# A change to a kernel

A Trainium2 kernel in raw Bass. Each change is traced through the code before it is run; then its result is given, and at the end why.

## The inputs

From the reference program:

~~~python
kernel_name = 'mk_adj_preln_d2_adj_r2_8ea906'
~~~

The reference program's inputs, by name, type and shape:

~~~text
x: float32 [2048, 256]
adj: int32 [2048, 2048]
L0_gnn_W_self: float32 [256, 256]
L0_gnn_b_self: float32 [256]
L0_gnn_W_nb: float32 [256, 256]
L0_gnn_b_nb: float32 [256]
L0_gnn_W_comb: float32 [512, 256]
L0_gnn_b_comb: float32 [256]
L1_gnn_in_W: float32 [256, 256]
L1_gnn_in_b: float32 [256]
L1_gnn_out_W: float32 [256, 256]
L1_gnn_out_b: float32 [256]
L1_gnn_r_W: float32 [256, 768]
L1_gnn_r_b: float32 [256]
L1_gnn_z_W: float32 [256, 768]
L1_gnn_z_b: float32 [256]
L1_gnn_h_W: float32 [256, 768]
L1_gnn_h_b: float32 [256]
L1_gnn_o1_W: float32 [256, 256]
L1_gnn_o1_b: float32 [256]
L1_gnn_o2_W: float32 [256, 256]
L1_gnn_o2_b: float32 [256]
~~~

## The kernel

This version passes the check below. Parts that the changes do not touch are left out, as marked.

~~~python
import concourse.bass as bass
from concourse import mybir
from contextlib import ExitStack
FP32 = mybir.dt.float32
FP16 = mybir.dt.float16
BF16 = mybir.dt.bfloat16
INT32 = mybir.dt.int32
ALU = mybir.AluOpType
ACT = mybir.ActivationFunctionType
P = 128
N = 2048
D = 256
NT = N // P
FT = D // P
NB = 4
BN = N // NB
BT = BN // P
GATES = 3 * D
KG = 6
STEPS = 5
HALF = NT // 2
M1, M2, M3, M4, M5, M6, M7 = range(7)
PLAIN = (M1, M6, M5, M2, M7, M3, M4)
EARLY = (M1, M2, M6, M5, M7, M3, M4)
LATE = (M1, M5, M2, M6, M3, M7, M4)
GATE = (M1, M5, M6, M2, M7, M3, M4)
FIRST = -2
LOADS = (M1, M6, M5, M2, M7, M3, M4)
SLOTS = 6
PARTS, AT_U2, AT_U3 = 9, 3, 9
ORDER = (0, 2, 1, 3)
LEAVES = ("L11", "L22", "L12", "L21")
SCALE = 2.0 ** 11
EPS = 1e-5
RING = 3
LEAD = 3
C_ID, C_ONE, C_END = 0, P, 2 * P
STAGE_AT = [8, 13, 14]
H2_BANKS = [6, 6, 6, 4]
H2_AT = 12
HIGH_AT = [1, 4, 8]
LOW_AT = [2, 5, 9]
TURN_AT = [4, 7, 10, 12]
WARM = 10
def graph_net(nc, x, adj, w_in, w_out, wg_t, w0_t, w_comb, w_o, cols, b_comb, o2_b, consts, out):
    ctx = ExitStack()
    with ctx:
        def sb(name, shape, dt):
            return ctx.enter_context(nc.sbuf_tensor(name, shape, dt))
        def sem(name):
            return ctx.enter_context(nc.semaphore(name))
        fused_d = nc.dram_tensor("fused_d", [P, 4, GATES], FP32, kind="Internal").ap()
        x1_d = nc.dram_tensor("x1_d", [P, NT, D], FP32, kind="Internal").ap()
        quad_d = nc.dram_tensor("quad_d", [2, 2, 7, P, HALF, BN], FP16, kind="Internal").ap()
        KB = 1024
# ... lines 56 to 58 left out
        def at(name, offset, shape, dt):
            return nc.alloc_sbuf_tensor_at(name, shape, dt, offset=slab_at + offset)
        A = at("A", 0, [P, NB, NT, BN], FP16)
        AT = at("AT", 64 * KB, [P, NB, NT, BN], FP16)
        SN = at("SN", 128 * KB, [P, NT, 2, D], FP16)
        work = at("work", 144 * KB, [P, 16384], mybir.dt.uint8)
        WG = at("WG", 160 * KB, [P, KG, GATES], FP32)
        ST = at("ST", 178 * KB, [P, FT, N], FP32)
        H = at("H", 194 * KB, [P, FT, BN], FP32)
        DR = at("DR", 198 * KB, [P, N], FP16)
# ... lines 69 to 72 left out
        LF = at("LF", 32 * KB, [P, 7, HALF, 2, P], FP16)
# ... lines 74 to 83 left out
        XS = at("XS", 152 * KB, [P, 4, BN], FP32)
# ... lines 85 to 94 left out
        TT = at("TT", 0, [P, 2, 2, BN], FP32)
        wo = at("wo", 8 * KB, [P, 2, 2 * D], FP32)
        ob = at("ob", 12 * KB, [P, D], FP32)
        cst = sb("cst", [P, C_END], FP32)
        id16 = sb("id16", [P, P], FP16)
        col = sb("col", [P, 16], FP32)
        gcol = sb("gcol", [P, 2, 6], FP32)
# ... lines 102 to 115 left out
        W12 = wflat[:, 3072:4096].rearrange("p (k n) -> p k n", k=4)
        bias0 = wflat[:, 4096:4096 + D]
        u_tmp = wflat[:, 4096 + D:4096 + 2 * D]
        mask = DR[:, :].rearrange("p (r n) -> p r n", r=4)
# ... lines 120 to 122 left out
        Hf = H[:, :, :].rearrange("p k n -> p (k n)")
        one_col = cst[:, C_ONE:C_ONE + P]
        late = [A[:, c, 8:16, :].rearrange("p t n -> p (t n)").bitcast(FP32) for c in range(4)]
        wgR = [late[w][:, 0:2 * GATES].rearrange("p (k n) -> p k n", k=2) for w in range(2)]
        b_combR = late[0][:, 2 * GATES:2 * GATES + D]
        ioR = late[2][:, 0:4 * D].rearrange("p (w j f) -> p w j f", w=2, j=2)
        w0R = late[2][:, 4 * D:8 * D].rearrange("p (j n) -> p j n", j=2)
        wcR = late[3][:, 0:4 * D].rearrange("p (j n) -> p j n", j=4)
        L0 = late[3][:, 4 * D:4 * D + 4 * P].rearrange("p (k r) -> p k r", k=4)
        h32 = AT[:, 1, :, :].rearrange("p t n -> p (t n)").bitcast(FP32).rearrange("p (t d) -> p t d", t=NT)
        scaled = AT[:, 2, :, :].rearrange("p t n -> p (t n)").bitcast(FP32)[:, 0:4 * GATES].rearrange(
            "p (w j n) -> p w j n", w=2, j=2)
        fusedS = AT[:, 3, :, :].rearrange("p t n -> p (t n)").bitcast(FP32)[:, 0:4 * GATES].rearrange(
            "p (k n) -> p k n", k=4)
        bank = [ctx.enter_context(nc.psum_tensor(f"bank{i}", [P, 512], FP32)) for i in range(8)]
        gate_bank = bank[4:8]
        ld_c, ld_w0, ld_o = sem("ld_c"), sem("ld_w0"), sem("ld_o")
        ld_w = [sem(f"ld_w_{w}") for w in ("in", "out")]
        ld_x = [sem(f"ld_x{i}") for i in range(2)]
        ld_ring = [sem(f"ld_ring{i}") for i in range(RING)]
        st_fused, st_x1, st_out = sem("st_fused"), sem("st_x1"), sem("st_out")
        id16_ready = sem("id16_ready")
        left_ready = sem("left_ready")
        fused_ready = sem("fused_ready")
        fused_out = sem("fused_out")
        w12_out = sem("w12_out")
        setup_done = sem("setup_done")
        w12_sum, gsum, gcol_out = sem("w12_sum"), sem("gsum"), sem("gcol_out")
        warm = sem("warm")
        var_ready, sqrt_ready = sem("var_ready"), sem("sqrt_ready")
        h_ready = sem("h_ready")
        h_hi, h_lo = sem("h_hi"), sem("h_lo")
        hT_ready, hT_act, hT_dve = sem("hT_ready"), sem("hT_act"), sem("hT_dve")
        conv = sem("conv")
        tr_ready = sem("tr_ready")
        at_act, at_dve = sem("at_act"), sem("at_dve")
        mask_ready, mask_used = sem("mask_ready"), sem("mask_used")
        agg_act, agg_dve = sem("agg_act"), sem("agg_dve")
        rdeg_ready = sem("rdeg_ready")
# ... lines 162 to 187 left out
        def quad(m, c, half):
            return m[:, c, :, :].rearrange("p (u h q) n -> p u h (q n)", u=2, h=2)[:, :, half, :]
        def half_banks(g):
            return bank[4 * (g % 2):4 * (g % 2) + 4]
        def x_of(n):
            return (X11, X12, X21, X22) if n >= 0 else first_X[n - FIRST]
        def xt_of(n):
            return (XT2, XT3, XT4) if n >= 0 else first_XT[n - FIRST]
        def xs_of(n):
            return XS if n >= 0 else first_XS
        def rt_of(n):
            return (RT2 if n >= 0 else first_RT2), RT3, RT4
        def bufs_of(n):
            return gate_buf if n >= 0 else first_gate
        def gate_place(n, j, op):
            return (LATE if n == FIRST + 1 and j == 0 else GATE).index(op)
        def place(n, x, op):
            return (EARLY if n % 2 == 0 and x == 0 else PLAIN).index(op)
        def act_place(n, x, what):
            return (("m1", "c11", "m5") if n % 2 == 0 and x == 0 else ("m1", "m5", "c11")).index(what)
        def leaf_tiles(p):
            return [(f, BT * (2 * p + h) + q) for f in range(2) for h in range(2) for q in range(BT)]
        @block.sync
        def _(sp):
            x_v = x.rearrange("(t p) d -> p t d", p=P)
            for w, w_half in enumerate((w_in, w_out)):
                sp.dma_start(ioR[:, w], w_half.rearrange("(j p) f -> p j f", p=P)).then_inc(ld_w[w], 16)
                sp.dma_start(wgR[w],
                             wg_t[w * D:w * D + D, :].rearrange("(k p) n -> p k n", p=P)).then_inc(ld_w[w], 16)
            for h in range(2):
                sp.dma_start(xs[:, 8 * h:8 * h + 8, :], x_v[:, 8 * h:8 * h + 8, :]).then_inc(ld_x[h], 16)
            sp.dma_start(w0R, w0_t.rearrange("(j p) n -> p j n", p=P)).then_inc(ld_w0, 16)
            sp.dma_start(wcR, w_comb.rearrange("(j p) n -> p j n", p=P)).then_inc(ld_w0, 16)
            adj_v = adj.rearrange("(b h r p) (c w) -> b c h p r w", b=NB, h=2, r=2, p=P, c=4)
            for k in range(2 * 4 * NB):
                b, c, h = k // 8, k // 2 % 4, k % 2
                if k >= RING:
                    sp.wait_ge(conv, 2 * (k - RING + 1))
# ... lines 226 to 234 left out
            for y, m in ((0, AT), (1, A)):
                for i, (op, c, half) in enumerate(((M5, 1, 0), (M6, 1, 1), (M7, 0, 0), (M4, 0, 1))):
                    sp.wait_ge(quad_sum, 4 * y + i + 1)
                    sp.dma_start(quad_d[y, 0, op].rearrange("p (u q) n -> p u (q n)", u=2),
                                 quad(m, c, half)).then_inc(sums_out[y], 16)
            sp.wait_ge(st_fused, 16)
            sp.wait_ge(sums_out[0], 16 * 4)
            own_v = [wg_t[2 * D + w * P:2 * D + w * P + P, :].rearrange("p (j f c) -> p j f c", j=3, f=2)
                     for w in range(2)]
            fused_v = fused_d.rearrange("p (w k) (j f c) -> p w j k f c", w=2, j=3, f=2)
# ... lines 245 to 248 left out
            for y, m in ((0, AT), (1, A)):
                for i, op in enumerate((M5, M6, M7, M4)):
                    o = spare[i][:, :, :] if i < 2 else quad(m, 2, i - 2)
                    sp.wait_ge(quad_sum, 8 + 4 * y + i + 1)
# ... lines 253 to 273 left out
            out_v = out.rearrange("(t p) d -> p t d", p=P)
            for b in range(NB):
                sp.wait_ge(o2_dve, 2 * (b + 1))
                sp.dma_start(out_v[:, BT * b:BT * b + BT, :], res[:, BT * b:BT * b + BT, :]).then_inc(st_out, 16)
            sp.wait_ge(st_out, 16 * NB)
        @block.gpsimd
        def _(pool):
            pool.wait_ge(ld_c, 48)
            for w in range(2):
                pool.wait_ge(ld_w[w], 32)
                for j in range(2):
                    nc.gpsimd.tensor_scalar(scaled[:, w, j, :], wgR[w][:, j, :], col[:, 2 * w + j:2 * w + j + 1], None,
                                            ALU.mult).then_inc(gsum, 1)
                pool.wait_ge(gsum, 3 * w + 2)
                nc.gpsimd.tensor_tensor(scaled[:, w, 0, :], scaled[:, w, 0, :], scaled[:, w, 1, :],
                                        ALU.add).then_inc(gsum, 1)
            pool.wait_ge(fused_out, 8)
            pool.dma_start(fused_d, fusedS).then_inc(st_fused, 16)
            for b in range(NB):
                pool.wait_ge(x1_ready, BT * (b + 1))
                pool.dma_start(x1_d[:, BT * b:BT * b + BT, :], xs[:, BT * b:BT * b + BT, :]).then_inc(st_x1, 16)
        @block.tensor
        def _(pe):
            ident = cst[:, C_ID:C_ID + P]
            def mm(o, l, r, start, stop, again=False):
                return pe.matmul(o, l, r, start=start, stop=stop, skip_group_check=again)
            pe.wait_ge(warm, 2)
            for e in range(WARM):
                mm(bank[7][:, :], idle16[:, 0:P], idle16[:, :], True, True)
            for e in range(4):
                w, f = e // 2, e % 2
                if f == 0:
                    pe.wait_ge(ld_w[w], 32)
                if e >= 2:
                    pe.wait_ge(fused_out, 2 * (e - 1))
                for part, (lo, hi) in enumerate(((0, 512), (512, GATES))):
                    for j in range(2):
                        last = mm(bank[4 + 2 * (e % 2) + part][:, 0:hi - lo], ioR[:, w, j, f * P:f * P + P],
                                  wgR[w][:, j, lo:hi], j == 0, j == 1)
                    last.then_inc(fused_ready, 1)
            def turn_h(b):
                pe.wait_ge(h_ready, b + 1)
                if b == 0:
                    pe.wait_ge(gcol_out, 1)
                else:
                    pe.wait_ge(hT_act, b)
                    pe.wait_ge(hT_dve, b)
                for f in range(FT):
                    for q in range(BT):
                        last = pe.transpose(bank[6 + f][:, q * P:q * P + P],
                                            h32[:, BT * b + q, f * P:f * P + P], ident)
                last.then_inc(hT_ready, 1)
            pe.wait_ge(ld_c, 48)
            pe.wait_ge(ld_w0, 32)
            for w in range(2):
                for i in range(2):
                    for j in range(2):
                        last = mm(bank[w][:, i * D:i * D + D], w0R[:, j, w * D + i * P:w * D + i * P + P],
                                  wcR[:, 2 * w + j, :], j == 0, j == 1)
            last.then_inc(w12_sum, 1)
            def biases():
                pe.wait_ge(left_ready, 1)
                pe.wait_ge(fused_out, 8)
                for j in range(4):
                    mm(bank[7][:, 0:D], L0[:, j, :], wcR[:, j, :], j == 0, False)
                mm(bank[7][:, 0:D], cst[0:1, C_ONE:C_ONE + P], b_combR[0:1, :], False, True)
                pe.wait_ge(gsum, 6)
                for w in range(2):
                    for t in range(6):
                        last = mm(bank[6][:, 6 * w + t:6 * w + t + 1], scaled[:, w, 0, t * P:t * P + P],
                                  cst[:, C_ONE:C_ONE + 1], True, True)
                last.then_inc(setup_done, 1)
            def turn_adj(i):
                b, m = i // NT, i % NT
                pe.wait_ge(conv, 4 * (4 * b + m // 4 + 1))
                if i == 0:
                    pe.wait_ge(id16_ready, 1)
                    pe.wait_ge(fused_out, 8)
                if i >= 3:
                    if i % 2 == 1:
                        pe.wait_ge(at_act, (i - 3) // 2 + 1)
                    else:
                        pe.wait_ge(at_dve, (i - 3) // 2 + 1)
                o = bank[3 + (i + 1) % 3][:, 0:256].bitcast(FP16)
                for q in range(BT):
                    last = pe.transpose(o[:, q * P:q * P + P], A[:, m // BT, BT * b + q, m % BT * P:m % BT * P + P], id16[:, :])
                last.then_inc(tr_ready, 1)
            def mean_sum(i):
                b, m = i // NT, i % NT
                pe.wait_ge(mask_ready, i + 1)
                if m % BT == 0 and b == 0:
                    pe.wait_ge(h_hi, m // BT + 1)
                    pe.wait_ge(h_lo, m // BT + 1)
                if m == 0 and b == 0:
                    pe.wait_ge(w12_out, 1)
                if m == 0 and b > 0:
                    pe.wait_ge(agg_act, b)
                    pe.wait_ge(agg_dve, b)
                    pe.wait_ge(rdeg_ready, b)
                mk = mask[:, i % 4, :]
                for s in range(2):
                    for f in range(FT):
                        mm(bank[f][:, :], hi_lo[:, m, s, f * P:f * P + P], mk, m == 0 and s == 0,
                           m == NT - 1 and s == 1)
                for q in range(BT):
                    last = pe.matmul(bank[2][:, BT * b + q:BT * b + q + 1], mk[:, q * P:q * P + P],
                                     one16[:, 0:1], start=(i == 0 and q == 0), stop=(m == NT - 1),
                                     skip_group_check=True)
                last.then_inc(mask_used, 1)
            def dense(b, half):
                if b == 0:
# ... lines 385 to 389 left out
                for q in (2 * half, 2 * half + 1):
# ... lines 391 to 393 left out
                    for f in range(FT):
                        mm(bank[6 + q % 2][:, 0:D], ST[:, f, n0:n0 + P], W12[:, f, :], f == 0, f == 1)
                pe.wait_ge(agg_act, b + 1)
                pe.wait_ge(agg_dve, b + 1)
                for q in (2 * half, 2 * half + 1):
                    o = bank[6 + q % 2]
                    for f in range(FT):
                        last = mm(o[:, D:2 * D], H[:, f, q * P:q * P + P], W12[:, 2 + f, :], f == 0, f == 1)
                    last.then_inc(dense_ready, 1)
            def turn_h2(b):
                pe.wait_ge(h2_ready, b + 1)
                pair = H2_BANKS[b]
                for f in range(FT):
                    for q in range(BT):
                        last = pe.transpose(bank[pair + f][:, q * P:q * P + P], h2[:, q, f * P:f * P + P], ident)
                last.then_inc(h2T_ready, 1)
            for i in range(LEAD):
                turn_adj(i)
            biases()
            for i in range(NT * NB):
                mean_sum(i)
                if i in TURN_AT:
                    turn_h(TURN_AT.index(i))
                if i % NT == H2_AT and i > NT:
                    turn_h2(i // NT - 1)
                if i + LEAD < NT * NB:
                    turn_adj(i + LEAD)
                if i % NT == NT - 1:
                    dense(i // NT, 0)
                if i % NT == 1 and i > NT:
                    dense(i // NT - 1, 1)
            def spread(b, m0, m1):
                def node_tile(m, first, end):
                    for s in range(2):
                        for f in range(FT):
                            l = SN[:, m, s, f * P:f * P + P]
                            start, stop = first and s == 0, end and s == 1
                            mm(half_banks(b)[f][:, :], l, AT[:, b, m, :], start, stop)
                            last = mm(half_banks(b)[2 + f][:, :], l, A[:, b, m, :], start, stop)
                    return last
                node_tile(m0, m0 == 0, False)
                if m0 + 1 < min(m1, NT - 1):
                    with pe.Fori(m0 + 1, min(m1, NT - 1)) as m:
                        node_tile(m, False, False)
                if m1 == NT:
                    last = node_tile(NT - 1, False, True)
                    return last
            def spread_degrees(w):
                for t in range(NT):
                    last = mm(gate_bank[t // BT][:, (t % BT) * P:(t % BT) * P + P], one16[:, :],
                              diag[:, w, t, :], True, True)
                    if t % BT == BT - 1:
                        last.then_inc(deg_ready, 1)
            def leaf(p, op, o):
                f, h = {"L11": (0, 0), "L12": (0, 1), "L22": (1, 1), "L21": (1, 0)}[op]
                for q in range(BT):
                    n0 = (2 * p + h) * BN + q * P
                    last = pe.transpose(o[:, q * P:q * P + P], ST[:, f, n0:n0 + P], ident)
                last.then_inc(leaf_ready, 1)
            def product(n, x, op, o, k0, k1):
                k = 14 * n + 7 * x + LOADS.index(op)
                b = slot[k % SLOTS]
                if k0 == 0:
                    pe.wait_ge(ld_slot[k % SLOTS], 16 * (k // SLOTS + 1))
                for t in range(k0, k1):
                    for h in range(2):
                        last = mm(o[:, :], LF[:, op, t, h, :], b[:, t, :],
                                  t == 0 and h == 0 and op in (M1, M5, M6),
                                  t == HALF - 1 and h == 1, True)
                if k1 == HALF:
                    last.then_inc(prod_ready, 1)
            def products(n, x):
                s, p = n // 2, n % 2
# ... lines 467 to 470 left out
                def second_uses(op):
                    if op == M2:
                        pe.wait_ge(prod_act, 3 * done + act_place(n, x, "m1") + 1)
                    if op == M7:
                        pe.wait_ge(prod_dve, 5 * done + 1)
                    if op == M3:
                        pe.wait_ge(prod_act, 3 * done + act_place(n, x, "m5") + 1)
                    if op == M4:
                        pe.wait_ge(prod_dve, 5 * done + 2)
# ... lines 480 to 512 left out
            def gate_group(n, j, last_step):
# ... lines 514 to 526 left out
                else:
                    third = {M1: r_state[:, 0, :], M2: r_state[:, 3, :], M3: r_state[:, 2, :],
                             M4: rt4[:, :], M5: r_state[:, 1, :], M6: rt2[:, :], M7: rt3[:, :]}
                def part(op, o, alone=False):
                    for k in range(FT):
                        mm(o[:, :], W7[:, op, j, k, :], right[op][:, k, :],
                           k == 0 and (alone or op in (M1, M5, M6)), False, True)
                    mm(o[:, :], W7[:, op, j, 2, :], third[op], False, True, True).then_inc(part_ready, 1)
                def turn_fresh():
                    if j == 0 and p == 1 and not last_step:
                        other = half_banks(g - 1)
                        pe.wait_ge(node_ready, 4 * u)
                        for e in range(4):
                            leaf(0, LEAVES[e], other[e])
# ... lines 541 to 645 left out
            def out1(b):
# ... lines 647 to 653 left out
                for o in range(2):
                    for f in range(FT):
                        last = mm(bank[2 * (b % 2) + o][:, :], wo[:, f, o * P:o * P + P],
                                  ST[:, f, b * BN:b * BN + BN], f == 0, f == 1)
                    last.then_inc(o1_ready, 1)
            def out2(b):
                pe.wait_ge(o1_act, 2 * (b + 1))
                if b == 0:
                    pe.wait_ge(value_ready, 24 * STEPS)
                if b >= 2:
                    pe.wait_ge(o2_dve, 2 * (b - 1))
                for q in range(BT):
                    for o in range(2):
                        last = mm(gate_bank[2 * (b % 2) + q // 2][:, (q % 2) * D:(q % 2) * D + D],
                                  TT[:, b % 2, o, q * P:q * P + P], wo[:, o, D:2 * D], o == 0, o == 1)
                    if q % 2 == 1:
                        last.then_inc(o2_ready, 1)
            out1(0)
            for b in range(NB):
# ... lines 673 to 676 left out
        def _(act):
            def copy(o, i, scale=1.0, **kw):
                return nc.scalar.activation(o, i, ACT.Copy, scale=scale, **kw)
            act.dma_start(cst[:, :], consts).then_inc(ld_c, 16)
            act.dma_start(col[:, :], cols).then_inc(ld_c, 16)
            act.dma_start(b_combR[0:1, :], b_comb).then_inc(ld_c, 16)
            def convert(k, r):
                b, c, h = k // 8, k // 2 % 4, k % 2
                if r == 0:
                    act.wait_ge(ld_ring[k % RING], 16 * (k // RING + 1))
                if k == 16:
                    act.wait_ge(setup_done, 1)
                    act.wait_ge(st_fused, 16)
                t = BT * b + 2 * h + r
                copy(A[:, c, t, :], ring[:, k % RING, r, :],
                     accum_out=degA[:, t, c:c + 1]).then_inc(conv, 1)
            def move_adj(i):
                b, m = i // NT, i % NT
                act.wait_ge(tr_ready, i + 1)
                if i == NT:
                    act.wait_ge(hT_ready, NB)
                    act.wait_ge(h_lo, 4)
                if i == 3 * NT:
                    act.wait_ge(st_fused, 16)
                copy(AT[:, b, m, :], bank[3 + (i + 1) % 3][:, 0:256].bitcast(FP16),
                     accum_out=degT[:, m, b:b + 1]).then_inc(at_act, 1)
            act.wait_ge(warm, 2)
            nc.scalar.activation(nrm[:, 2, 0:1], nrm[:, 3, 0:1], ACT.Sqrt)
            for e in range(4):
                for part, (lo, hi) in enumerate(((0, 512), (512, GATES))):
                    act.wait_ge(fused_ready, 2 * e + part + 1)
                    copy(fusedS[:, e, lo:hi], bank[4 + 2 * (e % 2) + part][:, 0:hi - lo],
                         1.0 / SCALE).then_inc(fused_out, 1)
            act.wait_ge(var_ready, 1)
            nc.scalar.activation(nrm[:, 1, :], nrm[:, 0, :], ACT.Sqrt).then_inc(sqrt_ready, 1)
            for k in range(2):
                for r in range(2):
                    convert(k, r)
            def high(q):
                act.wait_ge(h_ready, q + 1)
                nc.scalar.activation(hi_lo[:, BT * q:BT * q + BT, 0, :], h32[:, BT * q:BT * q + BT, :],
                                     ACT.Relu).then_inc(h_hi, 1)
            def move_h(q):
                act.wait_ge(hT_ready, q + 1)
                nc.scalar.activation(ST[:, 0, q * BN:q * BN + BN], bank[6][:, :], ACT.Relu,
                                     scale=1.0 / SCALE).then_inc(hT_act, 1)
            def combined():
                act.wait_ge(setup_done, 1)
                copy(gcol[:, :, :].rearrange("p w t -> p (w t)"), bank[6][:, 0:12])
                copy(bias0, bank[7][:, 0:D]).then_inc(gcol_out, 1)
            high(0)
            act.wait_ge(w12_sum, 1)
            for w in range(2):
                ins = copy(W12[:, 2 * w:2 * w + 2, :].rearrange("p k n -> p (k n)"), bank[w][:, :])
            ins.then_inc(w12_out, 1)
            def block_end(b):
                def sums():
                    act.wait_ge(mask_used, NT * (b + 1))
                    if b > 0:
                        act.wait_ge(h2T_ready, b)
                        act.wait_ge(sn_lo, b)
                    copy(H[:, 0, :], bank[0][:, :], 1.0 / SCALE).then_inc(agg_act, 1)
                def root():
                    act.wait_ge(var_ready, b + 2)
                    nc.scalar.activation(nrm[:, 1, 0:BT], nrm[:, 0, 0:BT], ACT.Sqrt).then_inc(sqrt_ready, 1)
                def state():
                    act.wait_ge(h2_ready, b + 1)
                    act.wait_ge(st_x1, 16 * (b + 1))
                    copy(SN[:, BT * b:BT * b + BT, 0, :], h2, SCALE).then_inc(sn_hi, 1)
                def turned():
                    act.wait_ge(h2T_ready, b + 1)
                    copy(ST[:, 0, b * BN:b * BN + BN], bank[H2_BANKS[b]][:, :]).then_inc(s_act, 1)
                return sums, root, state, turned
            for i in range(NT * NB):
                k = 2 * (i // 4 + 1) + i % 4 // 2
                if i == 0:
                    move_adj(0)
                if k < 8 * NB:
                    convert(k, i % 2)
                if i % NT == 0 and i:
                    block_end(i // NT - 1)[0]()
                if i % 2 == 0 and i:
                    move_adj(i)
                if i in HIGH_AT:
                    high(HIGH_AT.index(i) + 1)
                if i == LEAD:
                    combined()
                if i - LEAD in TURN_AT:
                    move_h(TURN_AT.index(i - LEAD))
                if i >= NT and i % NT in STAGE_AT:
                    block_end(i // NT - 1)[1 + STAGE_AT.index(i % NT)]()
            sums, root, state, turned = block_end(NB - 1)
            for stage in (sums, root, state, turned):
                stage()
            def out_pq(b):
                act.wait_ge(agg_done, b + 1)
                for f in range(FT):
                    copy(first_X[b // 2][b % 2][:, f, :], half_banks(b)[f][:, :]).then_inc(pq_act, 1)
            def leaf_first(i, order, banks):
                p, k0 = i % 2, BT * (i % 2)
                for op in order:
                    at_op = LEAVES.index(op)
                    act.wait_ge(leaf_ready, 4 * i + at_op + 1)
                    act.wait_ge(leaf_lo, 7 * i)
                    o = banks[op][:, :].rearrange("p (q n) -> p q n", q=BT)
                    copy(fresh[op][:, :, :], o).then_inc(leaf_act, 1)
                    copy(LF[:, (M1, M4, M2)[at_op], k0:k0 + BT, 0, :], o, SCALE).then_inc(leaf_hi, 1)
            def leaf_sums(i):
                k0 = BT * (i % 2)
                for count, op, m in ((2, "S2", M6), (1, "S1", M5), (3, "S3", M7), (4, "S4", M3)):
                    act.wait_ge(leaf_sum, 4 * i + count)
                    copy(LF[:, m, k0:k0 + BT, 0, :], fresh[op][:, :, :], SCALE).then_inc(leaf_hi, 1)
            def products(n, x):
                g = 5 * n + x
# ... lines 791 to 795 left out
                def take(what):
                    op, o, i = {"m1": (M1, m1, a), "m5": (M5, m5, c), "c11": (M2, x1f[:, 0, :], a)}[what]
                    act.wait_ge(prod_ready, base + place(n, x, op) + 1)
                    if what == "m5" and x == 1:
                        act.wait_ge(node_ready, 4 * (n - FIRST))
                    copy(o, i[:, :]).then_inc(prod_act, 1)
                if n % 2 == 0 and x == 0:
                    i = 2 * (n // 2) + 1
# ... lines 804 to 814 left out
            def gate_group(n, j, last_step):
# ... lines 816 to 821 left out
                act.wait_ge(part_ready, 7 * done + gate_place(n, j, M1) + 1)
                copy(m1_buf[:, g % 2, :], a[:, :]).then_inc(part_act, 1)
                act.wait_ge(part_ready, 7 * done + gate_place(n, j, M5) + 1)
                if n == FIRST and j == 1:
                    act.wait_ge(sums_out[4], 16 * 4)
                copy(buf[:, 2, :], c[:, :]).then_inc(part_act, 1)
                fresh_here = j == 0 and p == 1 and not last_step
                if fresh_here:
# ... lines 830 to 858 left out
        def _(dve):
            v = nc.vector
            chain = [0]
            def link(ins):
                chain[0] += 1
                ins.then_inc(dve_chain, 1)
                dve.wait_ge(dve_chain, chain[0])
            def row_stats(tiles, base):
                for t in tiles:
                    if base == 0 and len(tiles) == NT and t % 8 == 0:
                        dve.wait_ge(ld_x[t // 8], 16)
                    ins = v.bn_stats(stat[:, t - base, :], xs[:, t, :])
                link(ins)
            def variance(tiles, base):
                for t in tiles:
                    ins = v.bn_aggr(mv[:, t - base, :], stat[:, t - base, :])
                link(ins)
                n = len(tiles)
                v.tensor_scalar(nrm[:, 0, 0:n], mv[:, 0:n, 1], EPS, None, ALU.add).then_inc(var_ready, 1)
# ... lines 878 to 880 left out
            link(v.tensor_copy(id16[:, :], cst[:, C_ID:C_ID + P]))
            v.tensor_copy(one16[:, :], cst[:, C_ONE:C_ONE + P]).then_inc(id16_ready, 1)
            for j in range(4):
                ins = v.tensor_scalar(L0[:, j, :], one_col, col[:, 4 + j:5 + j], None, ALU.mult)
            ins.then_inc(left_ready, 1)
            row_stats(range(NT), 0)
            variance(range(NT), 0)
            def newton(n, count):
                dve.wait_ge(sqrt_ready, count)
                ve, rt, sc, rs = (nrm[:, j, 0:n] for j in range(4))
                link(v.reciprocal(sc, rt))
                link(v.tensor_tensor(sc, sc, ve, ALU.mult))
                link(v.tensor_tensor(sc, sc, rt, ALU.add))
                link(v.tensor_scalar(sc, sc, 0.5, None, ALU.mult))
                link(v.reciprocal(rs, sc))
                return rs
            rs = newton(NT, 1)
            link(v.tensor_scalar(rs, rs, SCALE, None, ALU.mult))
            def normal(q):
                for t in range(BT * q, BT * q + BT):
                    ins = v.tensor_scalar(h32[:, t, :], xs[:, t, :], mv[:, t, 0:1], nrm[:, 3, t:t + 1],
                                          ALU.subtract, ALU.mult)
                ins.then_inc(h_ready, 1)
            def low(q):
                dve.wait_ge(h_ready, q + 1)
                dve.wait_ge(h_hi, q + 1)
                v.scalar_tensor_tensor(out=hi_lo[:, BT * q:BT * q + BT, 1, :], in0=h32[:, BT * q:BT * q + BT, :],
                                       scalar=0.0, in1=hi_lo[:, BT * q:BT * q + BT, 0, :],
                                       op0=ALU.max, op1=ALU.subtract).then_inc(h_lo, 1)
            def turned_h(q):
                dve.wait_ge(hT_ready, q + 1)
                v.tensor_scalar(ST[:, 1, q * BN:q * BN + BN], bank[7][:, :], 0.0, 1.0 / SCALE,
                                ALU.max, ALU.mult).then_inc(hT_dve, 1)
# ... lines 914 to 916 left out
            def move_adj(i):
                b, m = i // NT, i % NT
                dve.wait_ge(tr_ready, i + 1)
                if i == 3 * NT + 1:
                    dve.wait_ge(st_fused, 16)
                v.tensor_scalar(AT[:, b, m, :], bank[3 + (i + 1) % 3][:, 0:256].bitcast(FP16), 1.0, None, ALU.mult,
                                ALU.add, accum_out=degT[:, m, b:b + 1]).then_inc(at_dve, 1)
            def make_mask(i):
                b, m = i // NT, i % NT
                if i % 2 == 0:
                    dve.wait_ge(at_act, i // 2 + 1)
                else:
                    dve.wait_ge(at_dve, i // 2 + 1)
                if i >= 4:
                    dve.wait_ge(mask_used, i - 3)
                v.tensor_scalar(mask[:, i % 4, :], AT[:, b, m, :], 0.0, None, ALU.is_gt).then_inc(mask_ready, 1)
            def sums(b):
                dve.wait_ge(mask_used, NT * (b + 1))
                if b > 0:
                    dve.wait_ge(h2T_ready, b)
                    dve.wait_ge(sn_hi, b)
                v.tensor_scalar(H[:, 1, :], bank[1][:, :], 1.0 / SCALE, None, ALU.mult).then_inc(agg_dve, 1)
                tiles = slice(BT * b, BT * b + BT)
                v.tensor_scalar(rdeg[:, tiles], bank[2][:, tiles], 1.0, None, ALU.max).then_inc(rdeg_ready, 1)
                dve.wait_ge(rdeg_ready, b + 1)
                link(v.reciprocal(rdeg[:, tiles], rdeg[:, tiles]))
            def residual(b, half):
                for q in (2 * half, 2 * half + 1):
                    t = BT * b + q
                    o = bank[6 + q % 2]
                    u = u_tmp[:, :]
                    dve.wait_ge(dense_ready, t + 1)
                    link(v.scalar_tensor_tensor(out=u, in0=o[:, D:2 * D], scalar=rdeg[:, t:t + 1], in1=bias0,
                                                op0=ALU.mult, op1=ALU.add))
                    link(v.tensor_tensor(u, u, o[:, 0:D], ALU.add))
                    v.scalar_tensor_tensor(out=xs[:, t, :], in0=u, scalar=0.0, in1=xs[:, t, :],
                                           op0=ALU.max, op1=ALU.add).then_inc(x1_ready, 1)
                    dve.wait_ge(x1_ready, t + 1)
            def normed(b, q0, q1):
                dve.wait_ge(dense_ready, BT * (b + 1))
                for q in range(q0, q1):
                    ins = v.tensor_scalar(h2[:, q, :], xs[:, BT * b + q, :], mv[:, q, 0:1], nrm[:, 3, q:q + 1],
                                          ALU.subtract, ALU.mult)
                if q1 == BT:
                    link(ins)
                    v.tensor_scalar(Hf, Hf, 0.0, None, ALU.max).then_inc(h2_ready, 1)
            def state(b):
                dve.wait_ge(sn_hi, b + 1)
                tiles = slice(BT * b, BT * b + BT)
                v.scalar_tensor_tensor(out=SN[:, tiles, 1, :], in0=h2, scalar=SCALE, in1=SN[:, tiles, 0, :],
                                       op0=ALU.mult, op1=ALU.subtract).then_inc(sn_lo, 1)
            def turned(b):
                dve.wait_ge(h2T_ready, b + 1)
                v.tensor_copy(ST[:, 1, b * BN:b * BN + BN], bank[H2_BANKS[b] + 1][:, :]).then_inc(s_dve, 1)
# ... lines 971 to 1014 left out
            def out_degrees(w, dst):
                for b in range(NB):
                    dve.wait_ge(deg_ready, NB * w + b + 1)
                    v.tensor_copy(dst[:, b * BN:b * BN + BN], gate_bank[b][:, :]).then_inc(deg_out, 1)
# ... lines 1019 to 1024 left out
            def out_pq(b):
                dve.wait_ge(agg_done, b + 1)
                for f in range(FT):
                    v.tensor_copy(first_X[b // 2][2 + b % 2][:, f, :], half_banks(b)[2 + f][:, :]).then_inc(pq_dve, 1)
            def leaf_sums(i, l21):
                l21 = l21[:, :].rearrange("p (q n) -> p q n", q=BT)
                l11, l12, l22, s2 = (fresh[op][:, :, :] for op in ("L11", "L12", "L22", "S2"))
                dve.wait_ge(leaf_ready, 4 * i + 4)
                dve.wait_ge(leaf_lo, 7 * i + 3)
                v.tensor_tensor(l22, l21, l22, ALU.add).then_inc(leaf_sum, 1)
                dve.wait_ge(leaf_sum, 4 * i + 1)
                v.tensor_tensor(s2, l22, l11, ALU.subtract).then_inc(leaf_sum, 1)
                dve.wait_ge(leaf_sum, 4 * i + 2)
                v.tensor_tensor(l11, l11, l21, ALU.subtract).then_inc(leaf_sum, 1)
                v.tensor_tensor(l12, l12, s2, ALU.subtract).then_inc(leaf_sum, 1)
            SPLITS = (("L11", M1), ("L22", M4), ("L12", M2), ("S2", M6), ("S1", M5), ("S3", M7), ("S4", M3))
            def leaf_low(i, first, end):
                k0 = BT * (i % 2)
                for e in range(first, end):
                    op, m = SPLITS[e]
                    dve.wait_ge(leaf_hi, 7 * i + e + 1)
                    if e < 3:
                        dve.wait_ge(leaf_act, 3 * i + e + 1)
                    else:
                        dve.wait_ge(leaf_sum, 4 * i + (2, 1, 3, 4)[e - 3])
                    v.scalar_tensor_tensor(out=LF[:, m, k0:k0 + BT, 1, :], in0=fresh[op][:, :, :], scalar=SCALE,
                                           in1=LF[:, m, k0:k0 + BT, 0, :], op0=ALU.mult,
                                           op1=ALU.subtract).then_inc(leaf_lo, 1)
            def quad_sums(p, x):
                m = (AT, A)[x]
                b11, b12, b21, b22 = (quad(m, 2 * p + c, h) for c, h in ((0, 0), (1, 0), (0, 1), (1, 1)))
                t1, t2 = (b12, b22) if p == 0 else (spare[0][:, :, :], spare[1][:, :, :])
                done = 8 * p + 4 * x
                v.tensor_tensor(t1, b12, b11, ALU.subtract).then_inc(quad_sum, 1)
                dve.wait_ge(quad_sum, done + 1)
                v.tensor_tensor(t2, b22, t1, ALU.subtract).then_inc(quad_sum, 1)
                dve.wait_ge(quad_sum, done + 2)
                v.tensor_tensor(b11, t2, b11, ALU.subtract).then_inc(quad_sum, 1)
                v.tensor_tensor(b21, b21, t2, ALU.subtract).then_inc(quad_sum, 1)
            def first_change(n):
                x11, x12, x21, x22 = x_of(n)
                v.tensor_tensor(x12[:, :, :], x12[:, :, :], x11[:, :, :], ALU.subtract).then_inc(x_ready, 1)
            def first_sums(n):
                u = n - FIRST
                x11, x12, x21, x22 = x_of(n)
                xt2, xt3, xt4 = xt_of(n)
                dve.wait_ge(x_ready, 4 * u + 1)
                v.tensor_tensor(xt2[:, :, :], x22[:, :, :], x12[:, :, :], ALU.subtract).then_inc(x_ready, 1)
                dve.wait_ge(x_ready, 4 * u + 2)
                v.tensor_tensor(xt3[:, :, :], xt2[:, :, :], x11[:, :, :], ALU.subtract).then_inc(x_ready, 1)
                v.tensor_tensor(xt4[:, :, :], x21[:, :, :], xt2[:, :, :], ALU.subtract).then_inc(x_ready, 1)
# ... lines 1076 to 1082 left out
                def taken(what):
                    dve.wait_ge(prod_act, 3 * done + act_place(n, x, what) + 1)
# ... lines 1085 to 1109 left out
            def squash_wait(n, j, i):
                dve.wait_ge(squashed, 12 * (n - FIRST) + 4 * j + i + 1)
            def state_of(n, tile):
                f, h = ((0, 0), (0, 1), (1, 1), (1, 0))[tile]
                c0 = (2 * (n % 2) + h) * BN
                return ST[:, f, c0:c0 + BN]
            def four_sums(ready, base, t1, t2, t3, t4, b11, b12, b21, b22):
                v.tensor_tensor(t1, b12, b11, ALU.subtract).then_inc(ready, 1)
                dve.wait_ge(ready, base + 1)
                v.tensor_tensor(t2, b22, t1, ALU.subtract).then_inc(ready, 1)
                dve.wait_ge(ready, base + 2)
                v.tensor_tensor(t3, t2, b11, ALU.subtract).then_inc(ready, 1)
                v.tensor_tensor(t4, b21, t2, ALU.subtract).then_inc(ready, 1)
            def own_sums(n):
                xs_, u = xs_of(n), n - FIRST
                if u >= 2:
                    dve.wait_ge(node_ready, 4 * (u - 1))
                four_sums(own_ready, 4 * u, xs_[:, 0, :], xs_[:, 1, :], xs_[:, 2, :], xs_[:, 3, :],
                          state_of(n, 0), state_of(n, 1), state_of(n, 3), state_of(n, 2))
            def reset_sums(n):
                b, u = bufs_of(n)[0], n - FIRST
                rt2, rt3, rt4 = rt_of(n)
                dve.wait_ge(rs2_ready, 4 * u + 4)
                four_sums(reset_ready, 4 * u, b[:, 1, :], rt2[:, :], rt3[:, :], rt4[:, :],
                          b[:, 0, :], b[:, 1, :], b[:, 3, :], b[:, 2, :])
            def reset_times_state(n, first, end):
                for i in range(first, end):
                    squash_wait(n, 0, i)
                    o = bufs_of(n)[0][:, ORDER[i], :]
                    v.tensor_tensor(o, o, state_of(n, ORDER[i]), ALU.mult).then_inc(rs2_ready, 1)
            def keep(n):
                u = n - FIRST
                dve.wait_ge(part_ready, 7 * (3 * u + 1) + 7)
                dve.wait_ge(rs2_ready, 4 * u + 4)
                for i in range(4):
                    squash_wait(n, 1, i)
                    s = state_of(n, ORDER[i])
                    v.scalar_tensor_tensor(out=s, in0=bufs_of(n)[1][:, ORDER[i], :], scalar=1.0, in1=s,
                                           op0=ALU.subtract, op1=ALU.mult).then_inc(kept_ready, 1)
            def renew(n, i):
                u = n - FIRST
                squash_wait(n, 2, i)
                o, s = bufs_of(n)[2][:, ORDER[i], :], state_of(n, ORDER[i])
                v.tensor_tensor(o, o, bufs_of(n)[1][:, ORDER[i], :], ALU.mult).then_inc(moved, 1)
                dve.wait_ge(moved, 4 * u + i + 1)
                dve.wait_ge(kept_ready, 4 * u + i + 1)
                v.tensor_tensor(s, o, s, ALU.subtract).then_inc(node_ready, 1)
# ... lines 1157 to 1168 left out
                def step(ins):
                    parts[0] += 1
                    ins.then_inc(part_dve, 1)
                def own_wait():
                    dve.wait_ge(part_dve, parts[0])
                def add_bias(o, i, f, nodes):
                    t = 2 * j + f
                    step(v.scalar_tensor_tensor(out=o, in0=degA_all[:, nodes], scalar=gcol[:, 0, t:t + 1],
                                                in1=i, op0=ALU.mult, op1=ALU.add))
                    own_wait()
                    return v.scalar_tensor_tensor(out=o, in0=degT_all[:, nodes], scalar=gcol[:, 1, t:t + 1],
                                                  in1=o, op0=ALU.mult, op1=ALU.add)
                def ready(op):
                    dve.wait_ge(part_ready, 7 * done + gate_place(n, j, op) + 1)
                def products_of(op):
                    return {M2: a, M3: c, M4: d if late else b, M6: b, M7: b}[op][:, :]
# ... lines 1185 to 1301 left out
def kernel(**inputs):
# ... lines 1303 to 1327 left out
    args = [nc.dram_tensor(f"in_{k}", v.shape, mybir.dt.from_np(v.dtype), kind="ExternalInput").ap()
            for k, v in arrays.items()]
    out = nc.dram_tensor("out", (N, D), FP32, kind="ExternalOutput").ap()
# ... lines 1331 to 1334 left out
~~~

## The check

Each version is built for the chip and then run in the instruction-level simulator with its race detector on. The run must end, and the outputs must be finite and agree with the reference within bounds. A version can fail by a data race, a semaphore race, a deadlock, NaN or inf, wrong values, a read of memory that it has not written, or a refusal by the build. The simulator fills memory that was never written with NaN and refuses most reads of bytes that still belong to an earlier tile.

## Change 1, to the kernel above

~~~diff
--- before.py
+++ after.py
@@ -138,6 +138,7 @@
         gate_bank = bank[4:8]
         ld_c, ld_w0, ld_o = sem("ld_c"), sem("ld_w0"), sem("ld_o")
         ld_w = [sem(f"ld_w_{w}") for w in ("in", "out")]
+        ld_wj = [sem(f"ld_w_in_rows{j}") for j in range(2)]
         ld_x = [sem(f"ld_x{i}") for i in range(2)]
         ld_ring = [sem(f"ld_ring{i}") for i in range(RING)]
         st_fused, st_x1, st_out = sem("st_fused"), sem("st_x1"), sem("st_out")
@@ -147,7 +148,8 @@
         fused_out = sem("fused_out")
         w12_out = sem("w12_out")
         setup_done = sem("setup_done")
-        w12_sum, gsum, gcol_out = sem("w12_sum"), sem("gsum"), sem("gcol_out")
+        w12_sum, gsum = sem("w12_sum"), sem("gsum")
+        bias_row, bias_out = sem("bias_row"), sem("bias_out")
         warm = sem("warm")
         var_ready, sqrt_ready = sem("var_ready"), sem("sqrt_ready")
         h_ready = sem("h_ready")
@@ -210,10 +212,11 @@
         @block.sync
         def _(sp):
             x_v = x.rearrange("(t p) d -> p t d", p=P)
-            for w, w_half in enumerate((w_in, w_out)):
-                sp.dma_start(ioR[:, w], w_half.rearrange("(j p) f -> p j f", p=P)).then_inc(ld_w[w], 16)
-                sp.dma_start(wgR[w],
-                             wg_t[w * D:w * D + D, :].rearrange("(k p) n -> p k n", p=P)).then_inc(ld_w[w], 16)
+            for j in range(2):
+                sp.dma_start(wgR[0][:, j, :], wg_t[j * P:j * P + P, :]).then_inc(ld_wj[j], 16)
+                sp.dma_start(ioR[:, 0, j, :], w_in[j * P:j * P + P, :]).then_inc(ld_wj[j], 16)
+            sp.dma_start(ioR[:, 1], w_out.rearrange("(j p) f -> p j f", p=P)).then_inc(ld_w[1], 16)
+            sp.dma_start(wgR[1], wg_t[D:2 * D, :].rearrange("(k p) n -> p k n", p=P)).then_inc(ld_w[1], 16)
             for h in range(2):
                 sp.dma_start(xs[:, 8 * h:8 * h + 8, :], x_v[:, 8 * h:8 * h + 8, :]).then_inc(ld_x[h], 16)
             sp.dma_start(w0R, w0_t.rearrange("(j p) n -> p j n", p=P)).then_inc(ld_w0, 16)
@@ -280,8 +283,11 @@
         def _(pool):
             pool.wait_ge(ld_c, 48)
             for w in range(2):
-                pool.wait_ge(ld_w[w], 32)
+                if w == 1:
+                    pool.wait_ge(ld_w[1], 32)
                 for j in range(2):
+                    if w == 0:
+                        pool.wait_ge(ld_wj[j], 32)
                     nc.gpsimd.tensor_scalar(scaled[:, w, j, :], wgR[w][:, j, :], col[:, 2 * w + j:2 * w + j + 1], None,
                                             ALU.mult).then_inc(gsum, 1)
                 pool.wait_ge(gsum, 3 * w + 2)
@@ -300,21 +306,26 @@
             pe.wait_ge(warm, 2)
             for e in range(WARM):
                 mm(bank[7][:, :], idle16[:, 0:P], idle16[:, :], True, True)
-            for e in range(4):
+            def fuse(e, j):
                 w, f = e // 2, e % 2
-                if f == 0:
-                    pe.wait_ge(ld_w[w], 32)
-                if e >= 2:
-                    pe.wait_ge(fused_out, 2 * (e - 1))
                 for part, (lo, hi) in enumerate(((0, 512), (512, GATES))):
-                    for j in range(2):
-                        last = mm(bank[4 + 2 * (e % 2) + part][:, 0:hi - lo], ioR[:, w, j, f * P:f * P + P],
-                                  wgR[w][:, j, lo:hi], j == 0, j == 1)
-                    last.then_inc(fused_ready, 1)
+                    last = mm(bank[4 + 2 * (e % 2) + part][:, 0:hi - lo], ioR[:, w, j, f * P:f * P + P],
+                              wgR[w][:, j, lo:hi], j == 0, j == 1)
+                    if j == 1:
+                        last.then_inc(fused_ready, 1)
+            for j in range(2):
+                pe.wait_ge(ld_wj[j], 32)
+                fuse(0, j)
+                fuse(1, j)
+            pe.wait_ge(ld_w[1], 32)
+            for e in range(2, 4):
+                pe.wait_ge(fused_out, 2 * (e - 1))
+                fuse(e, 0)
+                fuse(e, 1)
             def turn_h(b):
                 pe.wait_ge(h_ready, b + 1)
                 if b == 0:
-                    pe.wait_ge(gcol_out, 1)
+                    pe.wait_ge(bias_out, 1)
                 else:
                     pe.wait_ge(hT_act, b)
                     pe.wait_ge(hT_dve, b)
@@ -331,18 +342,19 @@
                         last = mm(bank[w][:, i * D:i * D + D], w0R[:, j, w * D + i * P:w * D + i * P + P],
                                   wcR[:, 2 * w + j, :], j == 0, j == 1)
             last.then_inc(w12_sum, 1)
-            def biases():
-                pe.wait_ge(left_ready, 1)
-                pe.wait_ge(fused_out, 8)
-                for j in range(4):
-                    mm(bank[7][:, 0:D], L0[:, j, :], wcR[:, j, :], j == 0, False)
-                mm(bank[7][:, 0:D], cst[0:1, C_ONE:C_ONE + P], b_combR[0:1, :], False, True)
-                pe.wait_ge(gsum, 6)
-                for w in range(2):
-                    for t in range(6):
-                        last = mm(bank[6][:, 6 * w + t:6 * w + t + 1], scaled[:, w, 0, t * P:t * P + P],
-                                  cst[:, C_ONE:C_ONE + 1], True, True)
-                last.then_inc(setup_done, 1)
+            pe.wait_ge(left_ready, 1)
+            pe.wait_ge(fused_out, 8)
+            for j in range(4):
+                mm(bank[7][:, 0:D], L0[:, j, :], wcR[:, j, :], j == 0, False)
+            mm(bank[7][:, 0:D], cst[0:1, C_ONE:C_ONE + P], b_combR[0:1, :], False, True).then_inc(bias_row, 1)
+            def bias_column(i):
+                if i == 0:
+                    pe.wait_ge(gsum, 6)
+                w, t = i // 6, i % 6
+                last = pe.matmul(bank[2][:, NT + i:NT + i + 1], scaled[:, w, 0, t * P:t * P + P],
+                                 cst[:, C_ONE:C_ONE + 1], start=False, stop=True, skip_group_check=True)
+                if i == 11:
+                    last.then_inc(setup_done, 1)
             def turn_adj(i):
                 b, m = i // NT, i % NT
                 pe.wait_ge(conv, 4 * (4 * b + m // 4 + 1))
@@ -409,9 +421,10 @@
                 last.then_inc(h2T_ready, 1)
             for i in range(LEAD):
                 turn_adj(i)
-            biases()
             for i in range(NT * NB):
                 mean_sum(i)
+                if i < 12:
+                    bias_column(i)
                 if i in TURN_AT:
                     turn_h(TURN_AT.index(i))
                 if i % NT == H2_AT and i > NT:
@@ -720,15 +733,13 @@
                 act.wait_ge(hT_ready, q + 1)
                 nc.scalar.activation(ST[:, 0, q * BN:q * BN + BN], bank[6][:, :], ACT.Relu,
                                      scale=1.0 / SCALE).then_inc(hT_act, 1)
-            def combined():
-                act.wait_ge(setup_done, 1)
-                copy(gcol[:, :, :].rearrange("p w t -> p (w t)"), bank[6][:, 0:12])
-                copy(bias0, bank[7][:, 0:D]).then_inc(gcol_out, 1)
             high(0)
             act.wait_ge(w12_sum, 1)
             for w in range(2):
                 ins = copy(W12[:, 2 * w:2 * w + 2, :].rearrange("p k n -> p (k n)"), bank[w][:, :])
             ins.then_inc(w12_out, 1)
+            act.wait_ge(bias_row, 1)
+            copy(bias0, bank[7][:, 0:D]).then_inc(bias_out, 1)
             def block_end(b):
                 def sums():
                     act.wait_ge(mask_used, NT * (b + 1))
@@ -759,8 +770,6 @@
                     move_adj(i)
                 if i in HIGH_AT:
                     high(HIGH_AT.index(i) + 1)
-                if i == LEAD:
-                    combined()
                 if i - LEAD in TURN_AT:
                     move_h(TURN_AT.index(i - LEAD))
                 if i >= NT and i % NT in STAGE_AT:
@@ -937,6 +946,8 @@
                     dve.wait_ge(sn_hi, b)
                 v.tensor_scalar(H[:, 1, :], bank[1][:, :], 1.0 / SCALE, None, ALU.mult).then_inc(agg_dve, 1)
                 tiles = slice(BT * b, BT * b + BT)
+                if b == 0:
+                    v.tensor_copy(gcol[:, :, :].rearrange("p w t -> p (w t)"), bank[2][:, NT:NT + 12])
                 v.tensor_scalar(rdeg[:, tiles], bank[2][:, tiles], 1.0, None, ALU.max).then_inc(rdeg_ready, 1)
                 dve.wait_ge(rdeg_ready, b + 1)
                 link(v.reciprocal(rdeg[:, tiles], rdeg[:, tiles]))
~~~

### Trace

1. Hunks in order.
 - a: adds `ld_wj` (two semaphores); `ld_w[0]` stays allocated.
 - b: replaces `gcol_out` with `bias_row` and `bias_out`.
 - c: on sync, the w=0 loads are split by j into `wgR[0][:, j, :]` and `ioR[:, 0, j, :]`; the w=1 loads keep `ld_w[1]`.
 - d: gpsimd waits on `ld_wj[j]` for w=0 and `ld_w[1]` for w=1.
 - e: `fuse(e, j)` reorders the matmuls into banks 4 to 7; `turn_h(0)` waits on `bias_out`.
 - f: the bias row (bank 7) moves ahead of the adjacency turns; the twelve bias columns move from bank 6 to bank 2, columns 16 to 27, with `start=False`.
 - g: the PE loop calls `bias_column(i)` for i < 12.
 - h: ACT drops `combined()`; the `bias0` copy goes before its loop.
 - i: DVE `sums(0)` copies bank 2 columns 16:28 to `gcol`.

2. Loads. `wg_t[j * P:j * P + P, :]` is the k=j slice of the former `"(k p) n -> p k n"`, and `w_in[j * P:...]` is likewise slice j of the former view, so the bytes match. Each `ld_wj[j]` gets 16 + 16 and is awaited only at 32, its total. The Trainium skill's DMA page warns that two DMAs sharing one semaphore can fill an intermediate count; waiting for the full sum of both avoids that.

3. Does anyone still wait on `ld_w[0]`? The printed waits are gpsimd's, now `if w == 1: pool.wait_ge(ld_w[1], 32)`, and PE's, now `pe.wait_ge(ld_w[1], 32)`. No printed line uses entry 0 or the removed `gcol_out`.

4. gpsimd counts. w=0: two products give gsum 1 and 2, wait 2, the add gives 3. w=1: 4 and 5, wait 5, the add gives 6. Of `wgR`, product j of w=0 reads only `wgR[0][:, j, :]`, covered by `ld_wj[j]`. No wait here depends on PE, so PE's later `gsum` 6 is reachable.

5. `fuse`. With j=0, e=0 opens banks 4 and 5 and e=1 opens banks 6 and 7. With j=1 the same four are closed.
 - Could the open groups clear each other? They sit in four distinct banks, and a start clears one bank.
 - `fused_ready` increments in order e0p0, e0p1, e1p0, e1p1: 1 to 4, matching ACT's `2 * e + part + 1`.
 - e=2 waits `fused_out` 2 (banks 4 and 5 read) and gives 5 and 6. e=3 waits 4 (banks 6 and 7 read) and gives 7 and 8.
 - Both j halves for e=0 and e=1 follow their own load waits.

6. Bias row. PE waits `left_ready` 1 and `fused_out` 8 before writing `bank[7][:, 0:D]`. ACT's last read of banks 6 and 7 is the copy that makes 8, so the bank is free. Operands: `wcR` has `ld_w0` 32, `cst` and `b_combR` have `ld_c` 48, L0 has `left_ready`. The warm-up matmuls in bank 7 are earlier on PE, and matmuls complete in program order.
 - Is there a cycle with ACT? ACT waits `bias_row` after `fused_out`, `convert`, `high(0)` and `w12_sum`. PE's two waits before it are `fused_out` 8, produced before all of those, and `left_ready`, which DVE produces before `row_stats`. There is no cycle.

7. Waits lost with `combined()` and `gcol_out`. `gcol_out` kept `turn_h(0)` off banks 6 and 7 until ACT had read them.
 - Bank 7: `pe.wait_ge(bias_out, 1)` follows the `bias0` copy.
 - Bank 6 now has only the fuse results before it, covered by `fused_out` 8.
 - DVE reads `bias0` in `residual` after `dense_ready`, which PE makes after `turn_h(0)`; the order runs ACT, `bias_out`, PE, `dense_ready`, DVE.
 - `bias0` sits in `wflat` at 4096:4352, directly after W12, which ACT writes just before it. The allocation of `wflat` is left out.

8. Bank 2 written bits. Could column 16+i accumulate on NaN or lose data? `mean_sum(0)` precedes `bias_column(0)` and its q=0 matmul has `start=(i == 0 and q == 0)`. The Trainium skill's PSUM page says such a start clears the bits of the whole 2 KiB bank over the quadrants written; the output covers 128 partitions. Column 16 is then clear and is overwritten. Trip i=5 writes column 21, the last i=11 writes column 27, each once.
 - Degree columns are `BT * b + q`, at most 15, so they are disjoint.
 - No later start touches bank 2 while the columns are pending: i=1 to 63 use `start=False`, fuse uses 4 to 7, W12 uses 0 and 1, and `turn_adj` uses 3, 4 and 5.
 - A bias start of True would have wiped the degree bits; it is False.

9. Column mapping. Column i holds w=i//6, t=i%6. The copy views `gcol` as `"p w t -> p (w t)"`, twelve fp32 from columns 16:28. A PSUM fp32 read into SBUF is legal on DVE. Scale 1 matches the old ACT copy.

10. DVE copy against PE. DVE waits `mask_used` 16 first; that comes from `mean_sum(15)`, after `bias_column(11)` on PE, so the columns are complete.
 - Could PE write bank 2 during the copy? The copy carries no increment. The next PE write to bank 2 is `mean_sum(16)`, which waits `rdeg_ready` 1. That increment is on the DVE instruction after the copy, and the skill calls the DVE queue strict FIFO, so it follows the copy. `agg_dve` alone would come too early, but it is not the only wait.
 - Turns and `dense(0, 0)` in between use banks 3 to 7 as printed; part of `dense` is left out.

11. `gcol` read. The printed reader is DVE's `add_bias`, in the gate phase. DVE has already executed `dve.wait_ge(rdeg_ready, b + 1)`, on an instruction behind the copy. That closes read-after-write on one engine, which the pipeline drain alone would not.

12. Longer lifetime of `scaled` (AT block 2), and the reuse of `wgR` (A tiles 8 to 15).
 - AT block 2 is overwritten from move i=32, which waits `tr_ready` 33; PE issues `turn_adj(32)` at trip 29, behind `bias_column(11)`.
 - A tiles 8 and up are written from `convert(16)`: k=16 at ACT trip 28, which still waits `setup_done` 1 and `st_fused` 16. `setup_done` follows `gsum` 6, every fuse and the bias row.

13. Does moving `setup_done` to PE trip 11 block ACT? PE trip 11 needs mask 12, hence ACT's `move_adj(10)` at trip 10 and DVE's `move_adj(11)`, `h_hi` 3 from `high(2)` at ACT trip 4, and `turn_h` at 4, 7 and 10. `turn_adj(14)` needs `conv` 16, from early `convert` calls. ACT reaches trip 28 only later. No cycle forms.

14. Weighing. Every new semaphore has a producer that does not depend on the wait for it, and every changed bank has an ordering line. The riskiest new access is the `gcol` copy out of bank 2, shared with the running degree sums; `pe.wait_ge(rdeg_ready, b)` closes the collision, and the single start at i=0 closes the bits. What remains open is unseen aliasing in omitted lines. The forecast is a pass.

Verdict before the run: it passes the check (chance of passing: 90 in 100).

### Result

The version passed the check.

## Why change 1 passed

A near version failed with a data race:

~~~text
PsumBankConflict: PSUM bank conflict (core 0): Activation READ(bank2) and the earlier DVE READ(bank2) both use PSUM bank 2, partitions 0-31, and nothing orders them: the earlier instruction is DVE instruction #97 and engine Activation is only synchronized with DVE instructions through #95.
Prior Instruction I-6348 : DVE TensorScalarPtr out=[dt.float32@rdeg_set:[[16, 128], [1, 4]]] in=[dt.float32@bank2_set:[[512, 128], [1, 4]], 1] op0=AluOpType.max reverse0=False op1=AluOpType.bypass reverse1=False apply_transpose=False is_tensor_scalar_addr=False is_scalar_tensor_tensor=False is_tensor_tensor_scan=False negate_second_output=False  update:S[rdeg_ready]++1
[cut]
~~~

From that version to this one:

~~~diff
--- before.py
+++ after.py
@@ -149,5 +149,5 @@
         w12_out = sem("w12_out")
         setup_done = sem("setup_done")
-        w12_sum, gsum, gcol_out = sem("w12_sum"), sem("gsum"), sem("gcol_out")
+        w12_sum, gsum = sem("w12_sum"), sem("gsum")
         bias_row, bias_out = sem("bias_row"), sem("bias_out")
         warm = sem("warm")
@@ -734,7 +734,4 @@
                 nc.scalar.activation(ST[:, 0, q * BN:q * BN + BN], bank[6][:, :], ACT.Relu,
                                      scale=1.0 / SCALE).then_inc(hT_act, 1)
-            def columns():
-                act.wait_ge(mask_used, NT)
-                copy(gcol[:, :, :].rearrange("p w t -> p (w t)"), bank[2][:, NT:NT + 12]).then_inc(gcol_out, 1)
             high(0)
             act.wait_ge(w12_sum, 1)
@@ -770,6 +767,4 @@
                 if i % NT == 0 and i:
                     block_end(i // NT - 1)[0]()
-                if i == NT:
-                    columns()
                 if i % 2 == 0 and i:
                     move_adj(i)
@@ -952,4 +947,6 @@
                 v.tensor_scalar(H[:, 1, :], bank[1][:, :], 1.0 / SCALE, None, ALU.mult).then_inc(agg_dve, 1)
                 tiles = slice(BT * b, BT * b + BT)
+                if b == 0:
+                    v.tensor_copy(gcol[:, :, :].rearrange("p w t -> p (w t)"), bank[2][:, NT:NT + 12])
                 v.tensor_scalar(rdeg[:, tiles], bank[2][:, tiles], 1.0, None, ALU.max).then_inc(rdeg_ready, 1)
                 dve.wait_ge(rdeg_ready, b + 1)
~~~

The riskiest place is bank 2, which now holds the running degree sums in columns 0 to 15 and the bias columns in 16 to 27. In this version both `gcol` and `rdeg` are read out of it before PE resumes at `mean_sum(16)`.

Here both reads sit on DVE. `v.tensor_copy(gcol...)` stands directly before the `rdeg` instruction that carries `.then_inc(rdeg_ready, 1)`, and PE's `pe.wait_ge(rdeg_ready, b)` holds the next write to the bank. The PSUM page's strict FIFO for the VectorE queue puts the copy ahead of that increment.

In the near version the copy was ACT's `columns()`, behind `act.wait_ge(mask_used, NT)`. That orders ACT after PE and what PE had waited for, not after DVE's `rdeg` read. DVE's `rdeg` read waits on the same semaphore, so nothing orders the two readers. The message names exactly this pair: an Activation read of bank2 and DVE's TensorScalarPtr that updates `rdeg_ready`. The rule is on the PSUM page: two engines on one bank and quadrant collide, reads against reads included.

The bits hold because the only start in bank 2 while the degree and bias columns are pending is at `i == 0 and q == 0`, before column 16 is written with `start=False`.

On a chip. No chip run of this version is shown, and a pass in the simulator leaves that open.

The trace in hindsight. The forecast was right. Step 10 decided it, with step 8 for the written bits: the copy's place before the `rdeg_ready` increment keeps PE out of bank 2. Step 10 tested only PE against the copy; that both bank 2 readers are on one engine, the point the near version broke, went unsaid. Recounted: `gsum` ends at 6, `fused_ready` at 8, columns 16 to 27, k=16 at trip 28, `turn_adj(32)` at trip 29, `conv` 16 for `turn_adj(14)`; all hold. Step 7 left the allocation of `wflat` open, and step 10 part of `dense`; the pass settles both for the simulator only.

To carry over. To carry over, when a PSUM bank gains a second result to be read out, check every pair of reading engines on that bank as well as writer against reader; putting both reads on one engine, with the increment that frees the bank attached to the second read itself, leaves no pair of reading engines and keeps the waiting writer behind both reads.
